# A change to a kernel

A Trainium2 kernel in raw Bass. Each change is traced through the code before it is run; then its result is given, and at the end why.

## The inputs

From the reference program:

~~~python
kernel_name = 'mk_seq_postln_d2_jaxref_r8_6c1e16'
~~~

The reference program's inputs, by name, type and shape:

~~~text
L0_attn_x: float32 [4, 512, 512]
L0_attn_A_log: float32 [512, 16]
L0_attn_D: float32 [512]
L0_attn_x_proj_w: float32 [48, 512]
L0_attn_dt_proj_w: float32 [512, 16]
L0_attn_dt_proj_b: float32 [512]
L0_ffn_router_w: float32 [512, 16]
L0_ffn_router_b: float32 [16]
L0_ffn_router_bias: float32 [16]
L0_ffn_ew1: float32 [16, 512, 128]
L0_ffn_eb1: float32 [16, 128]
L0_ffn_ew2: float32 [16, 512, 128]
L0_ffn_eb2: float32 [16, 128]
L0_ffn_ew3: float32 [16, 128, 512]
L0_ffn_eb3: float32 [16, 512]
L0_ffn_sw1: float32 [512, 256]
L0_ffn_sb1: float32 [256]
L0_ffn_sw2: float32 [512, 256]
L0_ffn_sb2: float32 [256]
L0_ffn_sw3: float32 [256, 512]
L0_ffn_sb3: float32 [512]
L1_attn_w_q: float32 [512, 512]
L1_attn_w_k: float32 [512, 512]
L1_attn_w_v: float32 [512, 512]
L1_attn_w_o: float32 [512, 512]
L1_ffn_w1: float32 [1792, 512]
L1_ffn_w1_scale: float32 [14, 4]
L1_ffn_w3: float32 [1792, 512]
L1_ffn_w3_scale: float32 [14, 4]
L1_ffn_w2: float32 [512, 1792]
L1_ffn_w2_scale: float32 [4, 14]
~~~

## The kernel

This version passes the check below. Parts that the changes do not touch are left out, as marked.

~~~python
from contextlib import ExitStack
import numpy as np
import concourse.bass as bass
from concourse import mybir
F32 = mybir.dt.float32
F32R = mybir.dt.float32r
ALU = mybir.AluOpType
ACT = mybir.ActivationFunctionType
AX = mybir.AxisListType
P = 128
BATCH, SEQ, DIM = 4, 512, 512
TOK = BATCH * SEQ
KC = DIM // P
TILES = TOK // P
NB = 512
BLOCKS = TOK // NB
PER_BLOCK = NB // P
STATE, RANK = 16, 16
EXPERTS, GROUPS, INTER = 16, 4, 128
MLPS = EXPERTS + 2
TOP = 2
TURN = 4
SORTED = -(-(TOP * TILES + EXPERTS - 1) // TURN) * TURN
WUP = 2 * KC * INTER
WN = WUP + DIM
HEADS, DK = 32, 16
GHEADS = P // DK
UNITS = BATCH * KC
# ... lines 29 to 35 left out
class Chain:
    def __init__(self, eng, sem):
        self.eng, self.sem, self.base, self.n = eng, sem, 0, 0
# ... lines 39 to 41 left out
    def settle(self):
        self.eng.wait_ge(self.sem, self.base + self.n)
    def enter(self, i, per):
        self.start, self.per = self.base + self.n, per
        self.base, self.n = self.start + i * per, 0
    def leave(self, times):
        assert self.n == self.per, (self.n, self.per)
        self.base, self.n = self.start + times * self.per, 0
# ... lines 50 to 63 left out
    def sb(name, shape, dt=F32):
        return ctx.enter_context(nc.sbuf_tensor(f"{tag}_{name}", shape, dt))
    def ps(name, shape):
        return ctx.enter_context(nc.psum_tensor(f"{tag}_{name}", shape, F32))
    def sem(name):
        sems.append(ctx.enter_context(nc.semaphore(f"{tag}_{name}")))
        return sems[-1]
# ... lines 71 to 74 left out
class Ahead:
    def __init__(self, nc, ctx, tag):
        sb, _, sem = scoped(nc, ctx, tag)
        self.raw = sb("raw", [P, KC * DIM])
        self.hi, self.lo = sb("hi", [P, KC * DIM], F32R), sb("lo", [P, KC * DIM], F32R)
        self.landed, self.hi_ready, self.lo_ready = sem("landed"), sem("hi_ready"), sem("lo_ready")
    def load(self, sp, src):
        sp.dma_start(self.raw[:].rearrange("p (c e) -> p c e", c=KC),
                     src.rearrange("(c p) e -> p c e", p=P)).then_inc(self.landed, 16)
    def split(self, pool):
        pool.wait_ge(self.landed, 16)
        pool.tensor_scalar(self.hi[:], self.raw[:], 1.0, 0.0, ALU.mult, ALU.add).then_inc(self.hi_ready, 1)
        pool.wait_ge(self.hi_ready, 1)
        pool.tensor_tensor(self.lo[:], self.raw[:], self.hi[:].bitcast(F32), ALU.subtract).then_inc(self.lo_ready, 1)
def three(pe, out, lh, ll, rh, rl, first, last):
    pe.matmul(out, lh, rh, start=first, stop=False)
    pe.matmul(out, lh, rl, start=False, stop=False)
    return pe.matmul(out, ll, rh, start=False, stop=last)
def ssm(nc, a, g):
    with ExitStack() as ctx:
        sb, ps, sem = scoped(nc, ctx, "ssm", reused=True)
# ... lines 96 to 105 stand in the diff
        alog = sb("alog", [P, KC, STATE])
        minus_a = sb("minus_a", [P, KC, STATE])
# ... lines 108 to 124 stand in the diff
        y = ps("y", [P, KC, NB])
        gaps, consts, zeroed, loaded, x_in = sem("gaps"), sem("consts"), sem("zeroed"), sem("loaded"), [sem(f"x_in{b}") for b in range(BATCH)]
        rows_ready, rows_copied, c_hi_ready, c_lo_ready = sem("rows_ready"), sem("rows_copied"), sem("c_hi_ready"), sem("c_lo_ready")
        stored, cleared, a_ready, d1_ready = [sem("stored0"), sem("stored1")], sem("cleared"), sem("a_ready"), sem("d1_ready")
# ... lines 129 to 145 stand in the diff
            sp.dma_start(wdt[:], a["dtprojT"]).then_inc(loaded, 16)
            sp.dma_start(dtb[:], a["dtb"]).then_inc(loaded, 16)
            sp.wait_ge(gaps, 1)
            for k in range(3):
                sp.dma_start(wx[:, :, k * GAP:k * GAP + STATE],
                             a["xprojT"].rearrange("(c p) r -> p c r", p=P)[:, :, k * STATE:(k + 1) * STATE]).then_inc(loaded, 16)
            sp.dma_start(alog[:], a["alog"].rearrange("(c p) n -> p c n", p=P)).then_inc(loaded, 16)
            sp.dma_start(d1[:], a["dcoef"]).then_inc(loaded, 16)
# ... lines 154 to 168 stand in the diff
                    sp.wait_ge(stored[b % 2], 32 * (b // 2 + 1))
                if n >= RING:
                    sp.wait_ge(dbx_ready, n - RING + 1)
                sp.dma_start(bbc[:, n % RING, :], g.brow_dram[m, b].partition_broadcast(P)).then_inc(b_in[n % RING], 16)
                if pooled(n):
                    if by_pool(n) >= RING:
# ... lines 175 to 214 stand in the diff
                                        bbc[:, n % RING, :].unsqueeze(1).to_broadcast([P, KC, NB]),
                                        ALU.mult).then_inc(dbx_ready, 1)
            def weigh_last(n):
                k = by_pool(n)
                pool.wait_ge(c_in[k % RING], 16 * (k // RING + 1))
                pool.wait_ge(h_ready, KC * (n + 1))
                if k >= 2:
# ... lines 222 to 244 stand in the diff
        def _(act):
            act.wait_ge(loaded, 112)
            nc.scalar.activation(minus_a[:], alog[:], ACT.Exp).then_inc(a_ready, 1)
            def copy_rows(b):
                act.wait_ge(rows_ready, b + 1)
                if b >= 2:
# ... lines 251 to 332 stand in the diff
            nc.vector.tensor_scalar(d1[:], d1[:], 1.0, None, ALU.add).then_inc(d1_ready, 1)
# ... lines 334 to 345 stand in the diff
                dve.wait_ge(c_ready, n + 1)
                if k >= 2:
                    dve.wait_ge(y_own, k - 1)
                nc.vector.tensor_tensor(hc[:, k % 2, :], cbc[:], h[:, n % 2, c, :], ALU.mult).then_inc(hc_ready, 1)
            def sums(b, c):
                if c < LAST:
                    dve.wait_ge(y_own, by_dve(STATE * (b + 1) - 1) + c + 1)
# ... lines 353 to 368 stand in the diff
                        else:
                            dve.wait_ge(hp_ready, by_pool(n - 1))
                    nc.vector.tensor_tensor_scan(h[:, n % 2, c, :], da[:, i % 2, :], dbx[:, n % 2, c, :], 0.0,
                                                 ALU.mult, ALU.add).then_inc(h_ready, 1)
                    if c:
# ... lines 374 to 385 stand in the diff
        def _(pe):
            def project_rows(b, c):
# ... lines 388 to 413 stand in the diff
                if n % STATE == 0:
# ... lines 415 to 429 stand in the diff
                    pe.matmul(y[:, c, :], g.ident[:], hp[:, k % 2, :], start=(m == 0),
                              stop=(m == STATE - 1)).then_inc(y_pool, 1)
                else:
                    k = by_dve(n) + c
                    pe.wait_ge(hc_ready, k + 1)
# ... lines 435 to 471 stand in the diff
    with ExitStack() as ctx:
        sb, ps, sem = scoped(nc, ctx, tag, reused=by_feature)
        stats = sb("stats", [P, TILES, 6])
        mv = sb("mv", [P, TILES, 2])
        std = sb("std", [P, TILES])
        rstd = sb("rstd", [P, TILES])
        eps = sb("eps", [P, 1])
        if quantise:
            amax, scale, inv = (sb(n, [P, TILES, KC]) for n in ("amax", "scale", "inv"))
            xq = sb("xq", [P, 2, DIM])
        RING = 4
        pr = [ps(f"pr{k}", [P, DIM]) for k in range(RING)] if by_feature else None
        pt = [ps(f"pt{k}", [P, KC, P]) for k in range(2)] if out is None else None
        x_ready = sem("x_ready")
        if by_feature:
            turned = sem("turned")
        if gather:
            GRING = 4
            rows = sb("rows", [P, GRING, TOP, DIM])
# ... lines 491 to 504 left out
        if gather:
            @block.gpsimd
            def _(pool):
                for t in range(TILES):
                    if t >= GRING:
                        pool.wait_ge(added, TOP * (t - GRING + 1))
                    for k in range(TOP):
                        nc.gpsimd.indirect_dma_start(rows[:, t % GRING, k, :], None, g.sorted_y,
                                                     bass.IndirectOffsetOnAxis(g.at[:, k, t:t + 1], 0)
                                                     ).then_inc(gathered[t % GRING], 16)
                ahead[1](pool)
        elif ahead:
            @block.gpsimd
            def _(pool):
                ahead[1](pool)
        @block.tensor
        def _(pe):
            def turn_in(t):
                if t >= RING:
                    pe.wait_ge(x_ready, t - RING + 1)
                for c in range(KC):
                    mm = pe.transpose(pr[t % RING][:, c * P:(c + 1) * P], g.XT[:, c, t * P:(t + 1) * P], g.ident[:])
# ... lines 527 to 530 left out
            for t in range(TILES + 1):
                if by_feature and 0 < t <= TILES - RING + 1:
                    turn_in(t + RING - 2)
                if t and out is None:
# ... lines 535 to 538 left out
                    for c in range(KC):
                        cols = slice(c * P, (c + 1) * P)
                        mm = pe.transpose(pt[m % 2][:, c, :], xq[:, m % 2, cols] if quantise else g.X[:, m, cols],
                                          g.ident[:])
                    mm.then_inc(x_turned, 1)
        @block.vector
        def _(dve):
# ... lines 546 to 548 left out
            def low_part(m):
                dve.wait_ge(hi_ready, m + 1)
                cols = slice(m * P, (m + 1) * P)
                nc.vector.tensor_tensor(g.XL[:, :, cols], pt[m % 2][:], g.XH[:, :, cols].bitcast(F32),
                                        ALU.subtract).then_inc(lo_ready, 1)
            def largest(m):
                dve.wait_ge(x_ready, m + 1)
                nc.vector.tensor_reduce(amax[:, m, :], g.X[:, m, :].rearrange("p (c k) -> p c k", k=P), AX.X,
                                        ALU.max, apply_absolute_value=True).then_inc(amax_ready, 1)
            def block_scale(m):
                dve.wait_ge(amax_ready, m + 1)
                nc.vector.tensor_scalar(scale[:, m, :], amax[:, m, :], 1.0 / FP8_MAX, 1e-12, ALU.mult,
                                        ALU.add).then_inc(scale_ready, 1)
            def inverse(m):
                dve.wait_ge(scale_ready, m + 1)
                nc.vector.reciprocal(inv[:, m, :], scale[:, m, :]).then_inc(inv_ready, 1)
            def quantised(m):
# ... lines 566 to 568 left out
                for c in range(KC):
                    cols = slice(c * P, (c + 1) * P)
                    nc.vector.tensor_scalar(xq[:, m % 2, cols], g.X[:, m, cols], inv[:, m, c:c + 1],
                                            scale[:, m, c:c + 1], ALU.mult, ALU.mult).then_inc(xq_ready, 1)
            def add_row(t, k):
# ... lines 574 to 577 left out
                nc.vector.scalar_tensor_tensor(out=g.Y[:, t, :], in0=rows[:, t % GRING, k, :],
                                               scalar=g.weight[:, k, t:t + 1], in1=g.Y[:, t, :],
                                               op0=ALU.mult, op1=ALU.add).then_inc(added, 1)
# ... lines 581 to 592 left out
            def centre(m):
                dve.wait_ge(rstd_ready, m + 1)
                nc.vector.tensor_scalar(g.X[:, m, :], source(m), mv[:, m, 0:1], rstd[:, m:m + 1], ALU.subtract,
# ... lines 596 to 600 left out
            elif quantise:
                stages = [(0, stats_of), (2, block_scale), (1, inverse_std), (0, variance), (2, inverse), (1, centre),
                          (2, quantised), (1, largest), (LAG, low_part)]
            elif out is None:
# ... lines 605 to 610 left out
        def _(act):
            act.wait_ge(eps_ready, 1)
            for t in range(TILES + LAG):
                if t >= LAG and out is None:
                    m = t - LAG
                    act.wait_ge(x_turned, m + 1)
                    nc.scalar.activation(g.XH[:, :, m * P:(m + 1) * P], pt[m % 2][:], ACT.Copy).then_inc(hi_ready, 1)
                if t < TILES:
                    act.wait_ge(var_ready, t + 1)
                    nc.scalar.activation(std[:, t:t + 1], mv[:, t, 1:2], ACT.Sqrt, bias=eps[:, 0:1]).then_inc(std_ready, 1)
                if quantise and 1 <= t <= TILES:
                    act.wait_ge(x_ready, t)
                    nc.scalar.activation(g.Y[:, t - 1, :], g.X[:, t - 1, :], ACT.Copy).then_inc(y_copied, 1)
        @block.sync
        def _(sp):
            if ahead:
                ahead[0](sp)
            if out is not None:
                rows = out.rearrange("(t p) d -> p t d", p=P)
                for t in range(0, TILES, 2):
                    sp.wait_ge(x_ready, t + 2)
                    sp.dma_start(rows[:, t:t + 2, :], g.X[:, t:t + 2, :]).then_inc(stored, 16)
# ... lines 633 to 640 left out
def shared_split(pool, g):
    pool.memset(g.router[:], 0.0).then_inc(g.router_pads, 1)
    for s in range(2):
        pool.wait_ge(g.shared_in[s], 16)
        pool.tensor_scalar(g.wh[s][:], g.raw[s][:, 0:WN], 1.0, 0.0, ALU.mult, ALU.add).then_inc(g.shared_hi, 1)
        pool.wait_ge(g.shared_hi, s + 1)
        pool.tensor_tensor(g.wl[s][:], g.raw[s][:, 0:WN], g.wh[s][:].bitcast(F32), ALU.subtract).then_inc(g.shared_lo, 1)
def route_and_share(nc, a, g):
    with ExitStack() as ctx:
        sb, ps, sem = scoped(nc, ctx, "route", reused=True)
# ... lines 651 to 654 left out
        b3 = sb("b3", [P, DIM])
        taken = 0
        def spare(shape):
            nonlocal taken
            n = int(np.prod(shape[1:]))
            flat = g.sums[0:shape[0], taken:taken + n]
# ... lines 661 to 669 left out
        one, two, three_ = (sb(n, [P, TILES]) for n in ("one", "two", "three"))
        gT = sb("gT", [P, TOK])
        upper, ones = sb("upper", [P, P]), sb("ones", [P, P])
        steps, before, tile_no = spare([P, TILES]), spare([P, EXPERTS, EXPERTS]), spare([P, SORTED])
# ... lines 674 to 679 left out
        at = spare([P, TOP, TILES])
# ... lines 681 to 686 left out
        py = [ps(f"py{k}", [P, DIM]) for k in range(PER_BLOCK)]
# ... lines 688 to 690 left out
        loaded, consts, pads = sem("loaded"), sem("consts"), sem("pads")
# ... lines 692 to 694 left out
        g_ready, u_ready, s_ready, hh_ready = sem("g_ready"), sem("u_ready"), sem("s_ready"), sem("hh_ready")
        h_ready, hl_ready, y_ready, y_added = sem("h_ready"), sem("hl_ready"), sem("y_ready"), sem("y_added")
        STEPS = 2 * BLOCKS
# ... lines 698 to 709 left out
        def _(pool):
            nc.gpsimd.memset(b3[:], 0.0).then_inc(pads, 1)
            nc.gpsimd.memset(ones[:], 1.0).then_inc(consts, 1)
            pool.wait_ge(consts, 1)
            nc.gpsimd.affine_select(out=upper[:], in_=ones[:], compare_op=ALU.is_gt, fill=0.0, base=0,
                                    pattern=[[1, P]], channel_multiplier=-1).then_inc(consts, 1)
# ... lines 716 to 781 left out
        def _(act):
# ... lines 783 to 790 left out
            for q in range(STEPS):
# ... lines 792 to 794 left out
                nc.scalar.activation(silu[:, q % 2, :], pg[q % 2][:], ACT.Silu,
                                     bias=g.raw[q // BLOCKS][:, WN:WN + 1]).then_inc(s_ready, 1)
# ... lines 797 to 801 left out
        def _(dve):
# ... lines 803 to 888 left out
            def add(q):
                for j in range(PER_BLOCK):
# ... lines 891 to 894 left out
                    base = g.X if q < BLOCKS else g.Y
# ... lines 896 to 901 left out
def sorted_experts(nc, a, g):
    with ExitStack() as ctx:
        sb, ps, sem = scoped(nc, ctx, "exp", reused=True)
# ... lines 905 to 913 left out
        py = [ps(f"py{k}", [P, DIM]) for k in range(2)]
        x_in, w_in = [sem(f"x_in{k}") for k in range(TURN)], [sem(f"w_in{k}") for k in range(TURN)]
# ... lines 916 to 918 left out
        x_turned, xl_ready, u_ready, h_ready = sem("x_turned"), sem("xl_ready"), sem("u_ready"), sem("h_ready")
# ... lines 920 to 1003 left out
        def _(act):
# ... lines 1005 to 1017 left out
            def gate(j, s):
                act.wait_ge(g_ready, j + 1)
                act.wait_ge(h_ready, j - 1 + AHEAD)
                nc.scalar.activation(silu[s % 2][:], pgu[s % 2][0][:, 0:P], ACT.Silu,
                                     bias=raw[s][:, WN:WN + 1]).then_inc(s_ready, 1)
# ... lines 1023 to 1052 left out
        sb, ps, sem = scoped(nc, ctx, "proj")
# ... lines 1054 to 1139 left out
def attend(nc, a, g):
    with ExitStack() as ctx:
        sb, ps, sem = scoped(nc, ctx, "att")
        SET = 4
        PAIRS = SET // 2
        ROWS = P // 2
        SETS = BATCH * HEADS // SET
        RING = 5
        STEPS = 4
        LEAD = 8
        TOTAL = SETS * STEPS
        TERMS = 3 * DK
        USED = TERMS + 2 * SET
# ... lines 1153 to 1170 left out
        minus_hi, minus_lo, max_turned, rows_ready, divided = (sem("minus_hi"), sem("minus_lo"), sem("max_turned"),
                                                               sem("rows_ready"), sem("divided"))
# ... lines 1173 to 1192 left out
        def load(sp, w):
# ... lines 1194 to 1197 left out
            for dst, which, parts in ((qs, 0, (0, 0, 1)), (ks, 1, (0, 1, 0))):
                for r, part in enumerate(parts):
                    src = g.qk_dram[which, part, unit, half * SET * DK:(half + 1) * SET * DK, :]
                    for k in range(2):
                        at = k * ROWS + r * DK
# ... lines 1203 to 1207 left out
        def load_max(sp, w):
            sp.wait_ge(rows_ready, w + 1)
            for k in range(2):
                at = k * ROWS + TERMS
# ... lines 1212 to 1215 left out
        def _(sp):
# ... lines 1217 to 1219 left out
            for slot in range(RING):
                for k in range(2):
                    at = k * ROWS + TERMS
# ... lines 1223 to 1232 left out
        def _(pool):
            nc.gpsimd.memset(select[:].bitcast(F32), 0.0).then_inc(selects, 1)
            for part in range(2):
                pool.wait_ge(selects, part + 1)
                nc.gpsimd.affine_select(out=select[:], in_=select[:].bitcast(F32), compare_op=ALU.not_equal, fill=1.0,
                                        base=-part * SET, pattern=[[-1, 2], [-2, PAIRS], [0, NB]],
                                        channel_multiplier=1).then_inc(selects, 1)
            g.wo.split(pool)
        @block.tensor
        def _(pe):
# ... lines 1243 to 1252 left out
            def first(step, pair):
# ... lines 1254 to 1259 left out
                for k in range(2):
                    m = 4 * step + 2 * pair + k
                    at = slice(k * ROWS, k * ROWS + TERMS)
# ... lines 1263 to 1271 left out
            def second(step, pair):
# ... lines 1273 to 1278 left out
                for k in range(2):
                    at = slice(k * ROWS, k * ROWS + USED)
# ... lines 1281 to 1327 left out
        def _(act):
            def exps(step, pair):
# ... lines 1330 to 1333 left out
                nc.scalar.activation(prob[step % 2][:, js, :], p_second[second_place(step, pair) % 2][:], ACT.Exp,
                                     scale=DK ** -0.5).then_inc(exp_done, 1)
            def copy_rows(w):
                act.wait_ge(max_turned, w + 1)
                if w >= 2:
                    act.wait_ge(m_in[(w - 2) % RING], 32 * ((w - 2) // RING + 1))
                nc.scalar.activation(rows[w % 2][:], p_second[maxima_place(w) % 2][0:2 * SET, 0, :],
                                     ACT.Copy).then_inc(rows_ready, 1)
# ... lines 1342 to 1357 left out
        def _(dve):
# ... lines 1359 to 1376 left out
            def divide(s):
# ... lines 1378 to 1384 left out
                tile, at = s // per * PER_BLOCK, s % per * SET * DK
# ... lines 1386 to 1409 left out
        sb, ps, sem = scoped(nc, ctx, "wo")
# ... lines 1411 to 1455 left out
class PairWeights:
    PAIR = 2 * P
    W13 = KC * 2 * PAIR
    WN = W13 + 2 * DIM
    PIECE = 512
    PIECES = WN // PIECE
    def __init__(self, nc, ctx, a):
        sb, _, sem = scoped(nc, ctx, "pairs")
# ... lines 1464 to 1479 left out
    def scale(self, pool, p):
# ... lines 1481 to 1486 left out
    def split(self, pool, p):
        s = p % 2
        for k in range(self.PIECES):
            at = slice(k * self.PIECE, (k + 1) * self.PIECE)
# ... lines 1491 to 1497 left out
def quantised_mlp(nc, a, g, out):
    with ExitStack() as ctx:
        sb, ps, sem = scoped(nc, ctx, "ffn")
        f = g.pair_weights
        PAIR, W13, wh, wl = f.PAIR, f.W13, f.wh, f.wl
        STEPS = FPAIRS * TILES
        LAST = STEPS - TILES
        EARLY = 8
# ... lines 1506 to 1509 left out
        scale = sb("scale", [P, 2])
# ... lines 1511 to 1520 left out
        py = [ps(f"py{k}", [P, DIM]) for k in range(2)]
        g_ready, s_ready, h_ready = sem("g_ready"), sem("s_ready"), sem("h_ready")
# ... lines 1523 to 1683 left out
    g.sorted_x = nc.dram_tensor("sorted_x", [SORTED * P, DIM], F32, kind="Internal").ap()
    g.sorted_y = nc.dram_tensor("sorted_y", [SORTED * P, DIM], F32, kind="Internal").ap()
    with ExitStack() as ctx:
        sb, _, sem = scoped(nc, ctx, "all")
        g.ident = sb("ident", [P, P])
        g.gate = sb("gate", [P, MLPS, TILES])
        g.weight, g.at = sb("weight", [P, TOP, TILES]), sb("at", [P, TOP, TILES], mybir.dt.int32)
        g.owner = sb("owner", [1, SORTED], mybir.dt.int32)
        sums = sb("sums", [P, KC * TOK])
        g.sums = sums
        g.XT = sums[:].rearrange("p (c t) -> p c t", c=KC)
        g.Y = sums[:].rearrange("p (t d) -> p t d", t=TILES)
        g.X = sb("X", [P, TILES, DIM])
# ... lines 1697 to 1787 left out
~~~

## The check

Each version is built for the chip and then run in the instruction-level simulator with its race detector on. The run must end, and the outputs must be finite and agree with the reference within bounds. A version can fail by a data race, a semaphore race, a deadlock, NaN or inf, wrong values, a read of memory that it has not written, or a refusal by the build. The simulator fills memory that was never written with NaN and refuses most reads of bytes that still belong to an earlier tile. The race detector takes semaphore waits and drains, with what follows from them, as order. Queue order serves between TensorE's matmuls and transposes, except in the row-tile case below; on another engine it does not order a compute instruction's write after an earlier compute instruction's read, whatever the distance. It also counts as data races, when nothing orders them, two engines on one PSUM bank and 32-partition quadrant, reads included; two matmuls from different row tiles of one tiling mode into one bank and quadrant; and two Pool instructions in which different Q7 cores both read or both write the same 16 partitions, the cores being counted from each operand's start partition. A wait on an engine's compute instruction covers its earlier compute instructions. Most reads of SBUF or PSUM bytes last written under another tensor's name are refused, padding included.

## Change 1, to the kernel above

~~~diff
--- before.py
+++ after.py
@@ -96,10 +96,10 @@
         GAP = 32
         ROWS = 2 * GAP + STATE
         AT_B, AT_C = slice(GAP, GAP + STATE), slice(2 * GAP, 2 * GAP + STATE)
+        AT_LO, BOTH = slice(3 * GAP, 3 * GAP + STATE), slice(2 * GAP, 4 * GAP)
         RING = 4
         STEPS = BATCH * STATE
         LAST = KC - 1
-        CLEARS = SORTED // BATCH
         wx = sb("wx", [P, KC, ROWS])
         wdt = sb("wdt", [RANK, DIM])
         dtb = sb("dtb", [P, KC])
@@ -108,17 +108,18 @@
         d1 = sb("d1", [P, KC])
         zero = sb("zero", [P, DIM])
         rows = sb("rows", [ROWS, 2, NB])
-        c_hi, c_lo = (sb(n, [ROWS, 2, NB], F32R) for n in ("c_hi", "c_lo"))
-        sel = sb("sel", [ROWS, STATE, P], F32R)
+        c_parts = sb("c_parts", [P, BATCH, NB], F32R)
+        sel = sb("sel", [P, STATE, P], F32R)
         dt, u = (sb(n, [P, 2, KC, NB]) for n in ("dt", "u"))
-        mag, pos, nrest, ln = (g.X[:, k * KC:(k + 1) * KC, :] for k in range(4))
+        ln = sb("ln", [P, KC, NB])
+        mag = g.X[:, 0:2 * KC, :].rearrange("p (s c) t -> p s c t", s=2)
+        pos = g.X[:, 2 * KC:4 * KC, :].rearrange("p (s c) t -> p s c t", s=2)
         bbc = sb("bbc", [P, RING, NB])
         cbs = sb("cbs", [P, RING, NB])
         dbx = sb("dbx", [P, 2, KC, NB])
         h = sb("h", [P, 2, KC, NB])
         hc = sb("hc", [P, 2, NB])
         hp = sb("hp", [P, 2, NB])
-        mask_of = sb("mask", [P, 2, NB])
         da = ps("da", [P, 2, NB])
         cbc = ps("cbc", [P, NB])
         aux = ps("aux", [P, NB])
@@ -129,17 +130,21 @@
         z_ready, mag_ready, pos_ready, e_ready = sem("z_ready"), sem("mag_ready"), sem("pos_ready"), sem("e_ready")
         one_ready, nrest_ready, ln_ready = sem("one_ready"), sem("nrest_ready"), sem("ln_ready")
         mask_ready, masked, dt_summed, dt_ready, u_ready = sem("mask_ready"), sem("masked"), sem("dt_summed"), sem("dt_ready"), sem("u_ready")
+        pos0_ready, rest0_ready, low0_ready, part0_ready = sem("pos0_ready"), sem("rest0_ready"), sem("low0_ready"), sem("part0_ready")
+        masked0, dt0_ready, u0_ready = sem("masked0"), sem("dt0_ready"), sem("u0_ready")
         b_in, c_in = [sem(f"b_in{k}") for k in range(RING)], [sem(f"c_in{k}") for k in range(RING)]
-        dbx_ready, h_ready, hc_ready, hp_ready = sem("dbx_ready"), sem("h_ready"), sem("hc_ready"), sem("hp_ready")
+        dbx0_ready, dbx_ready, h_ready, hc_ready, hp_ready = sem("dbx0_ready"), sem("dbx_ready"), sem("h_ready"), sem("hc_ready"), sem("hp_ready")
         y_own, y_pool, y_read = sem("y_own"), sem("y_pool"), sem("y_read")
         da_ready, c_ready = sem("da_ready"), sem("c_ready")
         block = ctx.enter_context(nc.Block())
         def pooled(n):
-            return n % STATE not in (9, 10, 11, 13)
+            return n // STATE == BATCH - 1 or n % STATE not in (5, 6)
         def by_pool(n):
             return sum(pooled(k) for k in range(n))
         def by_dve(n):
             return KC * n - by_pool(n)
+        def made(b, c):
+            return KC * (b - 1) + c + 1
         @block.sync
         def _(sp):
             sp.dma_start(g.XT[:, :, 0:NB], a["xT"].rearrange("(c p) t -> p c t", p=P)[:, :, 0:NB]).then_inc(x_in[0], 16)
@@ -154,15 +159,11 @@
             for b in range(1, BATCH):
                 sp.dma_start(g.XT[:, :, b * NB:(b + 1) * NB],
                              a["xT"].rearrange("(c p) t -> p c t", p=P)[:, :, b * NB:(b + 1) * NB]).then_inc(x_in[b], 16)
-            sp.wait_ge(zeroed, 1)
             def store_rows(b):
                 sp.wait_ge(rows_copied, b + 1)
                 sp.dma_start(g.brow_dram[:, b, :], rows[AT_B, b % 2, :]).then_inc(stored[b % 2], 16)
                 sp.dma_start(g.crow_dram[:, b, :], rows[AT_C, b % 2, :]).then_inc(stored[b % 2], 16)
             store_rows(0)
-            for b in range(BATCH):
-                at = g.sorted_x.rearrange("(t p) d -> p t d", p=P)[:, b * CLEARS:(b + 1) * CLEARS, :]
-                sp.dma_start(at, zero[:].unsqueeze(1).to_broadcast([P, CLEARS, DIM])).then_inc(cleared, 16)
             for n in range(STEPS):
                 b, m = n // STATE, n % STATE
                 if m == 0:
@@ -175,40 +176,51 @@
                         sp.wait_ge(hp_ready, by_pool(n) - RING + 1)
                     sp.dma_start(cbs[:, by_pool(n) % RING, :], g.crow_dram[m, b].partition_broadcast(P)
                                  ).then_inc(c_in[by_pool(n) % RING], 16)
-                if m == 5 and b + 1 < BATCH:
-                    store_rows(b + 1)
-            sp.wait_ge(cleared, 16 * BATCH)
+                if n == 1:
+                    store_rows(1)
+                if m == 9 and b + 2 < BATCH:
+                    store_rows(b + 2)
+                if n == RING:
+                    sp.wait_ge(zeroed, 1)
+                if RING <= n < RING + SORTED:
+                    sp.dma_start(g.sorted_x.rearrange("(t p) d -> p t d", p=P)[:, n - RING, :], zero[:]).then_inc(cleared, 16)
+            sp.wait_ge(cleared, 16 * SORTED)
         @block.gpsimd
         def _(pool):
             nc.gpsimd.memset(wx[:], 0.0).then_inc(gaps, 1)
-            nc.gpsimd.memset(zero[:], 0.0).then_inc(zeroed, 1)
             nc.gpsimd.memset(sel[:].bitcast(F32), 0.0).then_inc(consts, 1)
+            nc.gpsimd.memset(c_parts[:].bitcast(F32), 0.0).then_inc(consts, 1)
             nc.gpsimd.memset(g.ident[:], 0.0).then_inc(consts, 1)
-            pool.wait_ge(consts, 2)
-            nc.gpsimd.affine_select(out=sel[AT_C], in_=sel[AT_C].bitcast(F32), compare_op=ALU.not_equal, fill=1.0, base=0,
-                                    pattern=[[-1, STATE], [0, P]], channel_multiplier=1).then_inc(consts, 1)
             pool.wait_ge(consts, 3)
             nc.gpsimd.affine_select(out=g.ident[:], in_=g.ident[:], compare_op=ALU.not_equal, fill=1.0, base=0,
                                     pattern=[[-1, P]], channel_multiplier=1).then_inc(consts, 1)
-            def mask(b, c):
-                pool.wait_ge(nrest_ready, KC * b + c + 1)
+            pool.wait_ge(consts, 4)
+            nc.gpsimd.affine_select(out=sel[AT_C], in_=sel[AT_C].bitcast(F32), compare_op=ALU.not_equal, fill=1.0, base=0,
+                                    pattern=[[-1, STATE], [0, P]], channel_multiplier=1).then_inc(consts, 1)
+            pool.wait_ge(consts, 5)
+            nc.gpsimd.affine_select(out=sel[AT_LO], in_=sel[AT_LO].bitcast(F32), compare_op=ALU.not_equal, fill=1.0, base=0,
+                                    pattern=[[-1, STATE], [0, P]], channel_multiplier=1).then_inc(consts, 1)
+            pool.wait_ge(consts, 6)
+            nc.gpsimd.memset(zero[:], 0.0).then_inc(zeroed, 1)
+            def masked_ln(b, c):
+                pool.wait_ge(mask_ready, made(b, c))
                 pool.wait_ge(ln_ready, b + 1)
-                nc.gpsimd.tensor_scalar(mask_of[:, c % 2, :], nrest[:, c, :], -float(2 ** 23), 1.0, ALU.mult,
-                                        ALU.min).then_inc(mask_ready, 1)
-            def masked_ln(b, c):
-                pool.wait_ge(mask_ready, KC * b + c + 1)
-                nc.gpsimd.tensor_tensor(ln[:, c, :], ln[:, c, :], mask_of[:, c % 2, :], ALU.mult).then_inc(masked, 1)
+                nc.gpsimd.tensor_tensor(ln[:, c, :], ln[:, c, :], dt[:, b % 2, c, :], ALU.mult).then_inc(masked, 1)
             def scaled_x(b, c):
-                pool.wait_ge(dt_ready, KC * b + c + 1)
+                pool.wait_ge(dt_ready, made(b, c))
                 pool.wait_ge(x_in[b], 16)
-                if b >= 2:
-                    pool.wait_ge(dbx_ready, STATE * (b - 1))
                 nc.gpsimd.tensor_tensor(u[:, b % 2, c, :], dt[:, b % 2, c, :], g.XT[:, c, b * NB:(b + 1) * NB],
                                         ALU.mult).then_inc(u_ready, 1)
+            def first_inputs():
+                pool.wait_ge(b_in[0], 16)
+                for c in range(KC):
+                    pool.wait_ge(u0_ready, c + 1)
+                    mul = nc.gpsimd.tensor_tensor(dbx[:, 0, c, :], u[:, 0, c, :], bbc[:, 0, :], ALU.mult)
+                    mul.then_inc(dbx0_ready if c < LAST else dbx_ready, 1)
             def inputs(n):
                 pool.wait_ge(b_in[n % RING], 16 * (n // RING + 1))
                 if n % STATE == 0:
-                    pool.wait_ge(u_ready, KC * (n // STATE + 1))
+                    pool.wait_ge(u_ready, made(n // STATE, LAST))
                 if n >= 2:
                     pool.wait_ge(h_ready, KC * (n - 1))
                 nc.gpsimd.tensor_tensor(dbx[:, n % 2], u[:, n // STATE % 2],
@@ -222,23 +234,20 @@
                     pool.wait_ge(y_pool, k - 1)
                 nc.gpsimd.tensor_tensor(hp[:, k % 2, :], cbs[:, k % RING, :], h[:, n % 2, LAST, :],
                                         ALU.mult).then_inc(hp_ready, 1)
-            for c in range(KC):
-                mask(0, c)
-                masked_ln(0, c)
-            for c in range(KC):
-                scaled_x(0, c)
             for n in range(STEPS):
                 b, m = n // STATE, n % STATE
-                inputs(n)
+                if n == 0:
+                    first_inputs()
+                else:
+                    inputs(n)
                 if n >= 2 and pooled(n - 2):
                     weigh_last(n - 2)
                 if b + 1 < BATCH:
-                    if m in (10, 11):
-                        for c in range(2 * (m - 10), 2 * (m - 10) + 2):
-                            mask(b + 1, c)
-                            masked_ln(b + 1, c)
-                    if m >= 12:
-                        scaled_x(b + 1, m - 12)
+                    if m in (7, 8):
+                        masked_ln(b + 1, 2 * (m - 7))
+                        masked_ln(b + 1, 2 * (m - 7) + 1)
+                    if m in (11, 12, 13, 15):
+                        scaled_x(b + 1, (11, 12, 13, 15).index(m))
             weigh_last(STEPS - 2)
             weigh_last(STEPS - 1)
         @block.scalar
@@ -251,82 +260,97 @@
                     act.wait_ge(stored[b % 2], 32 * (b // 2))
                     act.wait_ge(z_ready, KC * (b - 1))
                 nc.scalar.activation(rows[:, b % 2, :], aux[0:ROWS, :], ACT.Copy).then_inc(rows_copied, 1)
-            def copy_c(b):
-                if b >= 2:
-                    act.wait_ge(c_ready, STATE * (b - 1))
-                nc.scalar.activation(c_hi[AT_C, b % 2, :], aux[AT_C, :], ACT.Copy).then_inc(c_hi_ready, 1)
             def z_of(b, c):
-                return y[:, c, :] if b == 0 else aux[:]
+                return y[:, c, :] if b < 2 else aux[:]
             def magnitude(b, c):
                 act.wait_ge(z_ready, KC * b + c + 1)
-                if b:
-                    act.wait_ge(dt_summed, KC * b)
-                nc.scalar.activation(mag[:, c, :], z_of(b, c), ACT.Abs, bias=dtb[:, c:c + 1]).then_inc(mag_ready, 1)
+                if b == 2:
+                    act.wait_ge(low0_ready, c + 1)
+                    act.wait_ge(ln_ready, 1)
+                if b > 2:
+                    act.wait_ge(dt_summed, made(b - 2, c))
+                nc.scalar.activation(mag[:, b % 2, c, :], z_of(b, c), ACT.Abs, bias=dtb[:, c:c + 1]).then_inc(mag_ready, 1)
             def positive(b, c):
-                nc.scalar.activation(pos[:, c, :], z_of(b, c), ACT.Relu, bias=dtb[:, c:c + 1]).then_inc(pos_ready, 1)
+                act.wait_ge(z_ready, KC * b + c + 1)
+                if b == 2:
+                    act.wait_ge(part0_ready, c + 1)
+                if b > 2:
+                    act.wait_ge(dt_summed, made(b - 2, c))
+                nc.scalar.activation(pos[:, b % 2, c, :], z_of(b, c), ACT.Relu, bias=dtb[:, c:c + 1]).then_inc(pos_ready, 1)
             def exponential(b, c):
                 act.wait_ge(mag_ready, KC * b + c + 1)
-                nc.scalar.activation(mag[:, c, :], mag[:, c, :], ACT.Exp, scale=-1.0).then_inc(e_ready, 1)
+                nc.scalar.activation(mag[:, b % 2, c, :], mag[:, b % 2, c, :], ACT.Exp, scale=-1.0).then_inc(e_ready, 1)
             def one(b, c):
                 act.wait_ge(e_ready, KC * b + c + 1)
-                nc.scalar.activation(ln[:, c, :], mag[:, c, :], ACT.Identity, bias=1.0).then_inc(one_ready, 1)
+                if b == 1:
+                    act.wait_ge(dt0_ready, c + 1)
+                else:
+                    act.wait_ge(dt_summed, made(b - 1, c))
+                nc.scalar.activation(ln[:, c, :], mag[:, b % 2, c, :], ACT.Identity, bias=1.0).then_inc(one_ready, 1)
             def negative_rest(b, c):
-                act.wait_ge(one_ready, KC * b + c + 1)
-                nc.scalar.activation(nrest[:, c, :], ln[:, c, :], ACT.Identity, bias=1.0, scale=-1.0).then_inc(nrest_ready, 1)
+                act.wait_ge(one_ready, made(b, c))
+                if b >= 2:
+                    act.wait_ge(dbx_ready, STATE * (b - 1))
+                nc.scalar.activation(u[:, b % 2, c, :], ln[:, c, :], ACT.Identity, bias=1.0, scale=-1.0).then_inc(nrest_ready, 1)
+            def mask(b, c):
+                act.wait_ge(nrest_ready, made(b, c))
+                if b == 2:
+                    act.wait_ge(da_ready, KC * STATE)
+                    act.wait_ge(u0_ready, c + 1)
+                if b > 2:
+                    act.wait_ge(da_ready, KC * STATE * (b - 1))
+                    act.wait_ge(u_ready, made(b - 2, c))
+                nc.scalar.activation(dt[:, b % 2, c, :], u[:, b % 2, c, :], ACT.Sign, scale=-1.0).then_inc(mask_ready, 1)
             def logarithm(b):
-                act.wait_ge(nrest_ready, KC * (b + 1))
-                nc.scalar.activation(ln[:], mag[:], ACT.Ln, bias=1.0).then_inc(ln_ready, 1)
+                act.wait_ge(e_ready, KC * (b + 1))
+                if b:
+                    act.wait_ge(nrest_ready, made(b, LAST))
+                nc.scalar.activation(ln[:], mag[:, b % 2], ACT.Ln, bias=1.0).then_inc(ln_ready, 1)
             def copy_dt(b, c):
-                act.wait_ge(dt_summed, KC * b + c + 1)
-                if b >= 2:
-                    act.wait_ge(da_ready, KC * STATE * (b - 1))
-                    act.wait_ge(u_ready, KC * (b - 1))
-                nc.scalar.activation(dt[:, b % 2, c, :], dt_sum(b, c), ACT.Copy).then_inc(dt_ready, 1)
-            def dt_sum(b, c):
-                return y[:, c, :] if b == 0 else aux[:]
+                act.wait_ge(dt_summed, made(b, c))
+                nc.scalar.activation(dt[:, b % 2, c, :], aux[:], ACT.Copy).then_inc(dt_ready, 1)
             copy_rows(0)
-            copy_c(0)
             for c in range(KC):
                 magnitude(0, c)
-                positive(0, c)
+                exponential(0, c)
+            logarithm(0)
+            copy_rows(1)
             for c in range(KC):
-                exponential(0, c)
-            for c in range(KC):
-                one(0, c)
-                negative_rest(0, c)
-            logarithm(0)
-            for c in range(KC):
-                copy_dt(0, c)
+                magnitude(1, c)
+                positive(1, c)
             for i in range(STEPS * KC):
                 n, c = i // KC, i % KC
-                b, m = n // STATE, n % STATE
+                b, j = n // STATE, i % (STATE * KC)
                 if i >= 2:
                     act.wait_ge(h_ready, i - 1)
                 if i == 0:
                     act.wait_ge(a_ready, 2)
-                if m == 0:
-                    act.wait_ge(dt_ready, KC * b + c + 1)
+                if n == 0:
+                    act.wait_ge(dt0_ready, c + 1)
+                elif n % STATE == 0:
+                    act.wait_ge(dt_ready, made(b, c))
                 nc.scalar.activation(da[:, i % 2, :], dt[:, b % 2, c, :], ACT.Exp,
-                                     scale=minus_a[:, c, m:m + 1]).then_inc(da_ready, 1)
+                                     scale=minus_a[:, c, n % STATE:n % STATE + 1]).then_inc(da_ready, 1)
+                if b + 2 < BATCH:
+                    if j == 8:
+                        copy_rows(b + 2)
+                    if j in (13, 17, 21, 25):
+                        magnitude(b + 2, (j - 13) // 4)
+                    if j in (14, 18, 22, 26):
+                        positive(b + 2, (j - 14) // 4)
                 if b + 1 < BATCH:
-                    if m == 1 and c == 0:
-                        copy_rows(b + 1)
-                    if m == 1 and c == 1:
-                        copy_c(b + 1)
-                    if 2 <= m < 2 + KC and c == 1:
-                        magnitude(b + 1, m - 2)
-                    if 2 <= m < 2 + KC and c == 2:
-                        positive(b + 1, m - 2)
-                    if m == 6:
-                        exponential(b + 1, c)
-                    if m == 7:
-                        one(b + 1, c)
-                    if m == 8:
-                        negative_rest(b + 1, c)
-                    if m == 9 and c == 0:
+                    if j < 4:
+                        exponential(b + 1, j)
+                    if 4 <= j < 8:
+                        one(b + 1, j - 4)
+                    if 9 <= j < 13:
+                        negative_rest(b + 1, j - 9)
+                    if j == 15:
                         logarithm(b + 1)
-                    if 11 <= m < 11 + KC and c == 3:
-                        copy_dt(b + 1, m - 11)
+                    if j in (16, 19, 20, 23):
+                        mask(b + 1, (16, 19, 20, 23).index(j))
+                    if j in (35, 40, 46, 51):
+                        copy_dt(b + 1, (35, 40, 46, 51).index(j))
         @block.vector
         def _(dve):
             dve.wait_ge(loaded, 112)
@@ -334,12 +358,40 @@
             dve.wait_ge(a_ready, 1)
             nc.vector.tensor_scalar(minus_a[:], minus_a[:], -1.0, None, ALU.mult).then_inc(a_ready, 1)
             dve.wait_ge(d1_ready, 1)
-            def low_c(b):
+            def split_c(b):
+                dve.wait_ge(rows_ready, b + 1)
+                dve.wait_ge(consts, 3)
+                nc.vector.tensor_scalar(c_parts[AT_C, b, :], aux[AT_C, :], 1.0, 0.0, ALU.mult, ALU.add).then_inc(c_hi_ready, 1)
                 dve.wait_ge(c_hi_ready, b + 1)
-                if b >= 2:
-                    dve.wait_ge(c_ready, STATE * (b - 1))
-                nc.vector.tensor_tensor(c_lo[AT_C, b % 2, :], aux[AT_C, :], c_hi[AT_C, b % 2, :].bitcast(F32),
+                nc.vector.tensor_tensor(c_parts[AT_LO, b, :], aux[AT_C, :], c_parts[AT_C, b, :].bitcast(F32),
                                         ALU.subtract).then_inc(c_lo_ready, 1)
+            def positive0(c):
+                dve.wait_ge(z_ready, c + 1)
+                nc.vector.tensor_scalar(pos[:, 0, c, :], y[:, c, :], dtb[:, c:c + 1], 0.0, ALU.add,
+                                        ALU.max).then_inc(pos0_ready, 1)
+            def rest0(c):
+                dve.wait_ge(e_ready, c + 1)
+                nc.vector.tensor_scalar(h[:, 0, c, :], mag[:, 0, c, :], 1.0, -1.0, ALU.add, ALU.add).then_inc(rest0_ready, 1)
+            def low0(c):
+                dve.wait_ge(rest0_ready, c + 1)
+                nc.vector.tensor_tensor(h[:, 1, c, :], mag[:, 0, c, :], h[:, 0, c, :], ALU.subtract).then_inc(low0_ready, 1)
+            def part0(c):
+                dve.wait_ge(low0_ready, c + 1)
+                dve.wait_ge(pos0_ready, c + 1)
+                nc.vector.tensor_tensor(h[:, 1, c, :], h[:, 1, c, :], pos[:, 0, c, :], ALU.add).then_inc(part0_ready, 1)
+            def masked_ln0(c):
+                dve.wait_ge(ln_ready, 1)
+                dve.wait_ge(rest0_ready, c + 1)
+                nc.vector.scalar_tensor_tensor(out=ln[:, c, :], in0=h[:, 0, c, :], scalar=0.0, in1=ln[:, c, :],
+                                               op0=ALU.is_gt, op1=ALU.mult).then_inc(masked0, 1)
+            def sum0(c):
+                dve.wait_ge(masked0, c + 1)
+                dve.wait_ge(part0_ready, c + 1)
+                nc.vector.tensor_tensor(dt[:, 0, c, :], h[:, 1, c, :], ln[:, c, :], ALU.add).then_inc(dt0_ready, 1)
+            def scaled_x0(c):
+                dve.wait_ge(dt0_ready, c + 1)
+                dve.wait_ge(x_in[0], 16)
+                nc.vector.tensor_tensor(u[:, 0, c, :], dt[:, 0, c, :], g.XT[:, c, 0:NB], ALU.mult).then_inc(u0_ready, 1)
             def weigh(n, c):
                 k = by_dve(n) + c
                 dve.wait_ge(h_ready, KC * n + c + 1)
@@ -353,16 +405,38 @@
                 else:
                     dve.wait_ge(y_pool, by_pool(STATE * (b + 1)))
                 xs = g.XT[:, c, b * NB:(b + 1) * NB]
-                dve.wait_ge(u_ready, KC * (b + 1))
+                if b:
+                    dve.wait_ge(u_ready, made(b, LAST))
+                else:
+                    dve.wait_ge(u0_ready, KC)
                 nc.vector.scalar_tensor_tensor(out=xs, in0=xs, scalar=d1[:, c:c + 1], in1=y[:, c, :],
                                                op0=ALU.mult, op1=ALU.add).then_inc(y_read, 1)
-            low_c(0)
+            split_c(0)
+            for c in range(KC):
+                positive0(c)
+            for c in range(KC):
+                rest0(c)
+                low0(c)
+            for c in range(KC):
+                part0(c)
+            for c in range(KC):
+                masked_ln0(c)
+                sum0(c)
+                scaled_x0(c)
+            split_c(1)
             for n in range(STEPS):
+                b, m = n // STATE, n % STATE
                 for c in range(KC):
                     i = n * KC + c
                     dve.wait_ge(da_ready, i + 1)
-                    if c == 0:
+                    if n == 0 and c < LAST:
+                        dve.wait_ge(dbx0_ready, c + 1)
+                    elif c == 0 or n == 0:
                         dve.wait_ge(dbx_ready, n + 1)
+                    if n == 0:
+                        dve.wait_ge(masked0, KC)
+                    if n == 1:
+                        dve.wait_ge(dt0_ready, KC)
                     if n >= 2:
                         if c < LAST or not pooled(n - 2):
                             dve.wait_ge(hc_ready, by_dve(n - 2) + c + 1)
@@ -374,12 +448,12 @@
                         weigh(n, c - 1)
                     elif n and not pooled(n - 1):
                         weigh(n - 1, LAST)
-                    if n % STATE == 1 and c == 3 and n + STATE < STEPS:
-                        low_c(n // STATE + 1)
-                    if n >= STATE and n % STATE == 0 and c:
-                        sums(n // STATE - 1, c - 1)
-                    if n >= STATE and n % STATE == 2 and c == 0:
-                        sums(n // STATE - 1, LAST)
+                    if m == 2 and c == 1 and b + 2 < BATCH:
+                        split_c(b + 2)
+                    if b and m == 0 and c:
+                        sums(b - 1, c - 1)
+                    if b and m == 2 and c == 0:
+                        sums(b - 1, LAST)
             for c in range(KC):
                 sums(BATCH - 1, c)
         @block.tensor
@@ -388,26 +462,34 @@
                 if c == 0:
                     pe.wait_ge(x_in[b], 16)
                     if b:
-                        pe.wait_ge(dt_ready, KC * b)
+                        pe.wait_ge(rows_copied, b)
+                        pe.wait_ge(c_lo_ready, b)
+                    if b > 2:
+                        pe.wait_ge(dt_ready, made(b - 2, LAST))
                 mm = pe.matmul(aux[0:ROWS, :], wx[:, c, :], g.XT[:, c, b * NB:(b + 1) * NB], start=(c == 0),
                                stop=(c == KC - 1))
                 if c == KC - 1:
                     mm.then_inc(rows_ready, 1)
             def project_z(b, c):
                 pe.wait_ge(rows_copied, b + 1)
-                if b:
+                if b == 1:
+                    pe.wait_ge(mag_ready, c + 1)
+                    pe.wait_ge(pos0_ready, c + 1)
+                if b >= 2:
                     pe.wait_ge(c_lo_ready, b + 1)
-                    pe.wait_ge(pos_ready, KC * b + c)
-                out = y[:, c, :] if b == 0 else aux[:]
+                    pe.wait_ge(pos_ready, KC * (b - 1) + c)
+                out = y[:, c, :] if b < 2 else aux[:]
                 pe.matmul(out, wdt[:, c * P:(c + 1) * P], rows[0:RANK, b % 2, :], start=True, stop=True).then_inc(z_ready, 1)
             def sum_dt(b, c):
-                pe.wait_ge(pos_ready, KC * (b + 1))
-                pe.wait_ge(masked, KC * b + c + 1)
-                out = y[:, c, :] if b == 0 else aux[:]
-                if b:
-                    pe.wait_ge(dt_ready, KC * b + c)
-                for k, part in enumerate((mag, nrest, ln, pos)):
-                    mm = pe.matmul(out, g.ident[:], part[:, c, :], start=(k == 0), stop=(k == 3))
+                pe.wait_ge(pos_ready, made(b, c))
+                pe.wait_ge(masked, made(b, c))
+                pe.wait_ge(nrest_ready, made(b, c))
+                if c or b == BATCH - 1:
+                    pe.wait_ge(dt_ready, made(b, c) - 1)
+                else:
+                    pe.wait_ge(pos_ready, made(b + 1, LAST))
+                for k, part in enumerate((mag[:, b % 2], u[:, b % 2], pos[:, b % 2], ln)):
+                    mm = pe.matmul(aux[:], g.ident[:], part[:, c, :], start=(k == 0), stop=(k == 3))
                 mm.then_inc(dt_summed, 1)
             def spread(n):
                 b = n // STATE
@@ -415,15 +497,15 @@
                     pe.wait_ge(c_lo_ready, b + 1)
                 if n:
                     pe.wait_ge(hc_ready, by_dve(n))
-                pe.matmul(cbc[:], sel[AT_C, n % STATE, :], c_hi[AT_C, b % 2, :], start=True, stop=False)
-                pe.matmul(cbc[:], sel[AT_C, n % STATE, :], c_lo[AT_C, b % 2, :], start=False, stop=True).then_inc(c_ready, 1)
+                pe.matmul(cbc[:], sel[BOTH, n % STATE, :], c_parts[BOTH, b, :], start=True, stop=True).then_inc(c_ready, 1)
             def gather(n, c):
                 b, m = n // STATE, n % STATE
                 if m == 0:
                     if b:
                         pe.wait_ge(y_read, KC * (b - 1) + c + 1)
                     else:
-                        pe.wait_ge(dt_ready, c + 1)
+                        pe.wait_ge(mag_ready, KC + c + 1)
+                        pe.wait_ge(pos_ready, made(1, c))
                 if c == LAST and pooled(n):
                     k = by_pool(n)
                     pe.wait_ge(hp_ready, k + 1)
@@ -435,37 +517,34 @@
                     pe.matmul(y[:, c, :], g.ident[:], hc[:, k % 2, :], start=(m == 0),
                               stop=(m == STATE - 1)).then_inc(y_own, 1)
             pe.wait_ge(loaded, 112)
-            pe.wait_ge(consts, 4)
-            for c in range(KC):
-                project_rows(0, c)
-            for c in range(KC):
-                project_z(0, c)
-            for c in range(KC):
-                sum_dt(0, c)
+            pe.wait_ge(consts, 6)
+            for b in range(2):
+                for c in range(KC):
+                    project_rows(b, c)
+                for c in range(KC):
+                    project_z(b, c)
             spread(0)
             for n in range(STEPS):
                 b, m = n // STATE, n % STATE
                 for c in range(LAST):
-                    if c == LAST - 1:
-                        ahead = n + 1 < STEPS and pooled(n)
-                        if ahead:
-                            spread(n + 1)
+                    if c == LAST - 1 and pooled(n) and n + 1 < STEPS:
+                        spread(n + 1)
                     gather(n, c)
                     if n >= 2 and c == 0 and pooled(n - 2):
                         gather(n - 2, LAST)
-                    if b + 1 < BATCH:
+                    if b + 2 < BATCH:
                         if m == 0:
-                            project_rows(b + 1, c)
-                        if 2 <= m < 2 + KC and c == 0:
-                            project_z(b + 1, m - 2)
-                        if 11 <= m < 11 + KC and c == 0:
-                            sum_dt(b + 1, m - 11)
+                            project_rows(b + 2, c)
+                        if m == 1 and c == 0:
+                            project_rows(b + 2, LAST)
+                        if 2 <= m < 2 + KC and c == 1:
+                            project_z(b + 2, m - 2)
+                    if b + 1 < BATCH and (m, c) in ((7, 1), (8, 2), (10, 0), (11, 1)):
+                        sum_dt(b + 1, ((7, 1), (8, 2), (10, 0), (11, 1)).index((m, c)))
                 if not pooled(n):
                     if n + 1 < STEPS:
                         spread(n + 1)
                     gather(n, LAST)
-                if m == 0 and b + 1 < BATCH:
-                    project_rows(b + 1, LAST)
             gather(STEPS - 2, LAST)
             gather(STEPS - 1, LAST)
 def normalise(nc, g, tag, by_feature, out=None, quantise=False, gather=False, ahead=None):
~~~

### Trace

**Step 1. The hunks.**
- Constants: adds `AT_LO` = partitions 96:112 and `BOTH` = 64:128; drops `CLEARS`.
- Tiles: `c_hi`/`c_lo` become `c_parts` [128,4,512]; `sel` gets 128 partitions; `ln` is a new tensor; `mag` and `pos` are two-slot views of `g.X`; `nrest` and `mask_of` go.
- Semaphores: eight new ones (`pos0_ready` to `u0_ready`, `dbx0_ready`); `pooled` changes; `made(b, c) = 4(b-1)+c+1`.
- SP: the clears of `sorted_x` move into the loop; `store_rows` is retimed.
- Pool: memsets and selects, `consts` up to 6; `mask` goes; `first_inputs` is new.
- ACT: `copy_c` goes; `mask` uses `Sign` into `dt`; `negative_rest` writes `u`; batch 1 uses `y` for z.
- DVE: `split_c` replaces `low_c` and reads `aux`; new batch-0 chain, with `positive0` reading `y`.
- PE: new waits in `project_rows`, `project_z`, `sum_dt`, `gather`; `spread` is one matmul over `BOTH`.

**Step 2. Space and operands.** Per partition `c_parts` takes 8192 bytes, as `c_hi` plus `c_lo` did. `ln` adds 8192 and `mask_of` frees 4096, so growth is 4096 bytes. The kernel-wide allocations are partly left out, so the total cannot be formed. PSUM tensors are unchanged: `da` 2 banks, `cbc` 1, `aux` 1, `y` 4. The subtraction in `split_c` has one PSUM input and one SBUF input, both starting at partition 64. Pool instructions touch SBUF only. Both `spread` operands start at partition 64 with 64 rows. On an output at partition 96 with inputs at 64, the Trainium skill does not state a refusal, so that point stays open.

**Step 3. First writes.** Does `spread` read unwritten bytes? It reads partitions 64–127 of `sel` and `c_parts`. Both are fully memset, counted in `consts` 1 and 2, and PE has `pe.wait_ge(consts, 6)`. `split_c` writes `c_parts` after `dve.wait_ge(consts, 3)`. Each Pool select waits on the previous count (3, 4, 5). Rows 80–95 and 112–127 hold zeros, so the product is hi plus lo.

**Step 4. `aux` after `project_rows(0)`.** PE ends the group with `mm.then_inc(rows_ready, 1)`, giving 1. Two readers follow.
- ACT `copy_rows(0)`: `act.wait_ge(rows_ready, b + 1)`, then it reads `aux[0:ROWS, :]`, partitions 0–79, quadrants 0, 1 and 2.
- DVE `split_c(0)`: `dve.wait_ge(rows_ready, b + 1)` and `dve.wait_ge(consts, 3)`, then it reads `aux[AT_C, :]` twice, partitions 64–79, quadrant 2.

`aux` is [128,512] fp32, a single bank. Is either read ordered after the other? DVE's earlier waits are `loaded` 112, `a_ready` 1 and `d1_ready` 1. `a_ready` 1 comes from the `Exp` on `alog`, which precedes `copy_rows(0)` on ACT, so it does not cover the copy. The wait `c_hi_ready` 1 is now met by DVE's own instruction. ACT's earlier waits are `loaded` 112 and `rows_ready` 1, and neither follows from DVE.

In the passing code `low_c` waited on `c_hi_ready`, raised by ACT's `copy_c`, which came after `copy_rows` and so covered it. That order left with `copy_c`. The Trainium skill ("PSUM — Partial Sum Buffer") states that a ScalarE read with a VectorE read on one bank and quadrant collides, and the check counts this as a data race. The pair is unordered on every schedule.

**Step 5. Later batches on `aux`.** `split_c(1)` follows `scaled_x0(3)`. Its latest ACT-derived wait is `ln_ready` 1, from `logarithm(0)`, which precedes `copy_rows(1)`. `copy_rows(1)` waits only on `rows_ready` 2, which follows `c_lo_ready` 1, not 2. The same fault recurs. The PE writes are guarded: `project_rows(1)` waits on `rows_copied` 1 and `c_lo_ready` 1, and `project_rows(3)` adds `dt_ready` 4.

**Step 6. `y` after `project_z(0, c)`.** `y[:, c, :]` is one bank, all four quadrants. ACT `magnitude(0, c)` waits on `z_ready` c+1 and reads it. DVE `positive0(c)` has only `dve.wait_ge(z_ready, c + 1)` and reads the same bank. It does not wait on `mag_ready`, and the `e_ready` wait comes later, in `rest0`. In the passing code both readers were on ACT. This is a second unordered pair, behind step 4, because `z_ready` 1 follows `rows_copied` 1. The overwrite by `project_z(1, c)` waits on `mag_ready` c+1 and `pos0_ready` c+1, which covers both readers.

**Step 7. Scratch use of `h`, `ln`, `u`, `dt`.**
- Scan n=0 overwrites `h[:,0]` after `masked0` 4, which covers `masked_ln0` and the earlier `low0`.
- Scan n=1 overwrites `h[:,1]` after `dt0_ready` 4, raised by its last reader `sum0`.
- `one(1, c)` overwrites `ln` after `dt0_ready` c+1.
- `negative_rest(2, c)` writes `u[:,0]` after `dbx_ready` 16. `first_inputs` raises `dbx_ready` once, at c=3, so the count stays n+1.
- `mask(2, c)` writes `dt[:,0]` after `da_ready` 64 and `u0_ready` c+1.
- `scaled_x` overwrites `u` after `dt_ready`, which follows `dt_summed`, the end of PE's read.

Each overwrite has its wait.

**Step 8. Cycles.** `store_rows(1)` at n=1 needs `rows_copied` 2. That needs `rows_ready` 2, which needs `x_in[1]`, issued earlier, and `c_lo_ready` 1, so it is reachable. `sum_dt(1,0)` at (7,1) needs `pos_ready` 8, raised at j=26 after `project_z(2,3)` at m=5, and `masked` 1, raised by Pool at m=7 after `mask_ready` 1 (j=16) and `ln_ready` 2 (j=15). `sum_dt(1,1)` at (8,2) needs `dt_ready` 1 from j=35. The preceding `gather(8,2)` needs scan i=35, whose `da` is issued just before `copy_dt` at j=35, and `copy_dt` needs only `dt_summed` 1. For `sum_dt(3,0)` the wait is `dt_ready` 8, raised in batch 1. None of these loops back on itself.

**Step 9. Counts and values.** `SORTED` = ⌈47/4⌉·4 = 48. The clears run for n=4 to 51, inside 64 steps, and the final wait is 16·48 = 768. `pos_ready` starts at batch 1, so `KC * (b - 1) + c` for b=2, c=1 is 5, namely `positive(2,0)`, the previous reader of `aux`. Batch 0 computes e − r + pos + (r>0)·ln with r = (e+1)−1. Later batches sum `mag`, `u` = −r, `pos` and ln·sign(r), the same quantity.

**Step 10. Forecast.** No printed line forces a build refusal, though the space total and the shifted output stay unproven. The first fault is step 4: ACT's `copy_rows(0)` and DVE's `split_c(0)` read quadrant 2 of the `aux` bank, both released by `rows_ready` 1, with no order between them. Step 6 on the `y` banks comes next, then step 5. The check is expected to stop on a PSUM bank conflict.

Verdict before the run: it fails with a data race (chance of passing: 4 in 100).

### Result

The version failed with a data race.

~~~text
PsumBankConflict: PSUM bank conflict (core 0): DVE READ(ssm_aux) and the earlier Activation READ(ssm_aux) both use PSUM bank 3, partitions 64-95, and nothing orders them: the earlier instruction is Activation instruction #2 and engine DVE is only synchronized with Activation instructions through #1.
Prior Instruction I-893 : ACT Activation wait:S[ssm_rows_ready]>=1 out=[dt.float32@ssm_rows_set:[[1024, 80], [1, 512]]] in=[dt.float32@ssm_aux_set:[[512, 80], [1, 512]], 0, 1, 0] func=ActivationFunctionType.Copy  update:S[ssm_rows_copied]++1
Current Instruction I-1691 : DVE TensorScalarPtr wait:S[ssm_consts]>=3 out=[dt.float32r@ssm_c_parts_set+131072:[[2048, 16], [1, 512]]] in=[dt.float32@ssm_aux_set+32768:[[512, 16], [1, 512]], 1, 0] op0=AluOpType.mult reverse0=False op1=AluOpType.add reverse1=False apply_transpose=False is_tensor_scalar_addr=False is_scalar_tensor_tensor=False is_tensor_tensor_scan=False negate_second_output=False  update:S[ssm_c_hi_ready]++1
~~~

## Trying a fix

Step 4 found this: Activation instruction #2 is `copy_rows(0)`, DVE is synchronized only through #1, and `split_c(0)` reads `ssm_aux` bank 3, partitions 64-95. Steps 5 and 6 give the siblings. `split_c` must wait on `rows_copied`, and `positive0` on `mag_ready`.

~~~diff
--- before.py
+++ after.py
@@ -360,5 +360,5 @@
             dve.wait_ge(d1_ready, 1)
             def split_c(b):
-                dve.wait_ge(rows_ready, b + 1)
+                dve.wait_ge(rows_copied, b + 1)
                 dve.wait_ge(consts, 3)
                 nc.vector.tensor_scalar(c_parts[AT_C, b, :], aux[AT_C, :], 1.0, 0.0, ALU.mult, ALU.add).then_inc(c_hi_ready, 1)
@@ -367,5 +367,5 @@
                                         ALU.subtract).then_inc(c_lo_ready, 1)
             def positive0(c):
-                dve.wait_ge(z_ready, c + 1)
+                dve.wait_ge(mag_ready, c + 1)
                 nc.vector.tensor_scalar(pos[:, 0, c, :], y[:, c, :], dtb[:, c:c + 1], 0.0, ALU.add,
                                         ALU.max).then_inc(pos0_ready, 1)
~~~

Each new count is raised by the ACT read of the same bank, itself after the PE write, so both orders follow. ACT reaches `copy_rows(1)` and every batch-0 `magnitude` without `c_lo_ready` 2 or `pos0_ready`, and `copy_rows(2)` precedes the `da` that scan 9 needs, so no cycle appears. PE still waits for both readers. The output shifted to partition 96 and the values remain unrun risks that the first fault may have hidden. Chance of passing: 85 in 100.

The patched version passed the check.

The run confirms that the version with both waits passes the check; it was not run on a chip. The patch cures the unordered reads on `aux` and orders those on `y[:, c, :]`. No run had only one of the two lines, so that `positive0` needed its wait rests on the code. What it gives up is DVE starting on a bank beside ACT, an overlap of reads that the rule forbids. For `split_c(2)` and `split_c(3)` the new wait adds no order on `aux`: each already follows ACT's copy through the `da_ready` wait of the scan before it.

## Why change 1 failed

The deciding rule is stated in the check and in the Trainium skill ("PSUM — Partial Sum Buffer"): two engines may not access one PSUM bank and quadrant unordered, reads included.

In the original kernel `low_c` read `aux[AT_C, :]` after its wait on `c_hi_ready`, which ACT's `copy_c` raised after `copy_rows`.

A chip would be harmed whenever the reads overlap: that page reports error status 1004 and mostly wrong read data for this pairing.

The trace in hindsight. Step 4 decided it, and the message bears it out. Steps 5 and 6 hold on the printed lines, but no run reports either pair.

Step 2's space total rested on left-out lines. Its two doubts, space and the output at partition 96, are settled for the build, which accepted the kernel. The pass of the patched version bears out steps 7 to 9 in the simulator only.

To carry over. When a change moves a PSUM access to another engine, or removes the instruction whose semaphore an engine waited on, list every engine that reads or writes that bank and quadrant. For each pair on two engines, check that waits, direct or through other instructions, put one access after the other's completion. A shared wait on the producing matmul alone leaves two readers unordered.
